# A change to a kernel

A Trainium2 kernel in raw Bass for eight cores. Each change is traced through the code before it is run; then its result is given, and at the end why.

## The inputs

From the reference program:

~~~python
kernel_name = 'mk_hybrid_d1_jaxref_r8_df8f11'
~~~

The reference program's inputs, by name, type and shape, before any split over the cores:

~~~text
L0_attn_a_x: float32 [4, 1024, 128]
L0_attn_a_w_qkv: float32 [128, 384]
L0_attn_a_w_out: float32 [128, 128]
L0_attn_a_b_out: float32 [128]
L0_attn_a_gamma: float32 [128]
L0_attn_a_beta: float32 [128]
L0_attn_b_norm_w: float32 [128]
L0_attn_b_skip_w: float32 [256, 128]
L0_attn_b_in_w: float32 [256, 128]
L0_attn_b_conv_w: float32 [256, 1, 4]
L0_attn_b_conv_b: float32 [256]
L0_attn_b_wd1: float32 [64, 256]
L0_attn_b_wd2: float32 [256, 64]
L0_attn_b_wd2_b: float32 [256]
L0_attn_b_wb: float32 [16, 256]
L0_attn_b_wc: float32 [16, 256]
L0_attn_b_A_log: float32 [256, 16]
L0_attn_b_W_D: float32 [256]
L0_attn_b_out_w: float32 [128, 256]
L0_ffn_w_router: float32 [128, 8]
L0_ffn_fc1_w: float32 [8, 128, 256]
L0_ffn_fc2_w: float32 [8, 128, 128]
L0_ffn_gate_w: float32 [128, 256]
L0_ffn_up_w: float32 [128, 256]
L0_ffn_down_w: float32 [256, 128]
~~~

## The kernel

This version passes the check below. Parts that the changes do not touch are left out, as marked.

~~~python
from contextlib import ExitStack
import concourse.bass as bass
from concourse import mybir
F32 = mybir.dt.float32
F32R = mybir.dt.float32r
BF16 = mybir.dt.bfloat16
ALU = mybir.AluOpType
ACT = mybir.ActivationFunctionType
AX_X = mybir.AxisListType.X
CORES = 8
BATCHES, S, D = 4, 1024, 128
P = 128
TB = S // P
HALF = S // 2
HALVES = S // HALF
CT = HALF // P
H, HD = 16, 8
HG = 4
GROUPS = H // HG
STRIP = P // HG
TERMS = STRIP // HD
E, TOPK, I = 8, 2, 128
NE = E + 2
PARTS = 3
ME, MN, MR, MC = 256, 16, 64, 4
# ... lines 26 to 29 left out
KERN_EPS = 1e-6
SCALE = float(HD) ** -0.5
VW = HD + 1
class Names:
    pass
class Chain:
    def __init__(self, sem):
        self.sem, self.n = sem, 0
    def did(self, ins):
        ins.then_inc(self.sem, 1)
        self.n += 1
    def wait(self, eng):
        eng.wait_ge(self.sem, self.n)
class Tokens:
    def __init__(self, nc, ctx, name):
        sb = lambda n, s: ctx.enter_context(nc.sbuf_tensor(f"{name}_{n}", s, F32))
        sem = lambda n: ctx.enter_context(nc.semaphore(f"{name}_{n}"))
        self.stats, self.moments = sb("stats", [P, TB, 6]), sb("moments", [P, TB, 2])
        self.var_eps, self.rstd = sb("var_eps", [P, TB]), sb("rstd", [P, TB])
        self.var_ready, self.rstd_ready = sem("var_ready"), sem("rstd_ready")
        self.step = Chain(sem("steps"))
    def take(self, dve, tiles, src):
        for t in tiles:
            self.step.did(dve.bn_stats(self.stats[:, t], src(t)))
        self.step.wait(dve)
        for t in tiles:
            self.step.did(dve.bn_aggr(self.moments[:, t], self.stats[:, t]))
        self.step.wait(dve)
        r = slice(tiles[0], tiles[-1] + 1)
        dve.tensor_scalar(self.var_eps[:, r], self.moments[:, r, 1], LN_EPS, None, ALU.add).then_inc(self.var_ready, 1)
    def root(self, pool, k, n, tiles):
        r = slice(tiles[0], tiles[-1] + 1)
        pool.wait_ge(self.var_ready, n + 1)
        pool.tensor_tensor(self.rstd[:, r], self.var_eps[:, r], k.minus_half[:, r], ALU.pow).then_inc(self.rstd_ready, 1)
    def norm(self, dve, t, out, src):
        return dve.tensor_scalar(out, src, self.moments[:, t, 0:1], self.rstd[:, t:t + 1], ALU.subtract, ALU.mult)
# ... lines 66 to 71 stand in the diff
ACT_EXTRA = 12
FIRST_CHUNK = dict(turn_heads=35, heads_out=37, project_heads=40, out_sum=41, out_stats=42, out_scale=43, in_stats=46,
                   in_norm=49, turn_xn=50, xn_out=51, xn_low=51, route=52, compare=52, rank=54, take=57, tanh=57,
                   shares=59, turn_parts=60, parts_out=61)
ON_DVE = "out_sum", "out_stats", "out_scale", "in_stats", "in_norm", "xn_low", "compare", "rank", "take", "shares"
HALF_SETS = {2: (True, False, True, False), 3: (True, False, True, True), 4: (True, True, True, True), 1: (False, False, True, False)}
HALVES_ON_ACT = {2: 1, 4: 3, 9: 1, 13: 3, 14: 3, 16: 3, 22: 3, 27: 3, 31: 3, 32: 3, 36: 1, 38: 3, 40: 3, 41: 3, 42: 3,
                 44: 4, 47: 4, 48: 3, 49: 3, 53: 4, 54: 3, 56: 3, 57: 3, 58: 3, 59: 3, 63: 3}
ON_ACT = [on for m in range(STEPS) for on in HALF_SETS[HALVES_ON_ACT.get(m, 2)]]
PLACE = [sum(ON_ACT[v] == ON_ACT[q] for v in range(q)) for q in range(2 * PAIRS)]
FIRST = ("k", 0, 0), ("q", 0, 0)
COMPACT = ("k", 1), ("k", 0), ("q", 0), ("q", 1)
COMPACT_AT = None, 0, 1, 9
STRIP_TERMS = {"k": ((0, 2), (1, 3)), "q": ((0, 1), (2, 3))}
# ... lines 86 to 93 stand in the diff
            tasks[m] = ("first", stage)
    return tasks
def attention(nc, k, a, ff):
    with ExitStack() as ctx:
        sb = lambda n, s, d=F32: ctx.enter_context(nc.sbuf_tensor("att_" + n, s, d))
        pb = lambda n, w: ctx.enter_context(nc.psum_tensor("att_" + n, [P, w], F32))
        sem = lambda n: ctx.enter_context(nc.semaphore("att_" + n))
        tokens = Tokens(nc, ctx, "att_in")
        w_qk = {"q": sb("w_q", [P, GROUPS, P]), "k": sb("w_k", [P, GROUPS, P])}
        w_v = sb("w_v", [P, D])
        low_rows = sb("low_rows", [P, 4])
        xn, xnT = k.xn, sb("xnT", [P, S])
        high = sb("high", [P, 2, HALF], F32R)
# ... lines 107 to 116 stand in the diff
        weights_loaded, rows_loaded = sem("weights_loaded"), sem("rows_loaded")
        xn_ready, xn_turned, xnT_ready = sem("xn_ready"), sem("xn_turned"), sem("xnT_ready")
        projected, high_ready, first_split = sem("projected"), sem("high_ready"), sem("first_split")
        strips_loaded = [sem(f"strips_loaded{n}") for n in range(len(SPREAD_SETS))]
        v_projected, v_ready = sem("v_projected"), sem("v_ready")
        scored, act_relu, dve_relu, valued = sem("scored"), sem("act_relu"), sem("dve_relu"), sem("valued")
        o_copied, o_turned, o_steps, o_done = sem("o_copied"), sem("o_turned"), sem("o_steps"), sem("o_done")
        block = ctx.enter_context(nc.Block())
        ff.psX = ff.psY = psM
        halves = [slice(h * HALF, (h + 1) * HALF) for h in range(HALVES)]
        tiles = [list(range(h * CT, (h + 1) * CT)) for h in range(HALVES)]
        tasks = misc_tasks()
        weights_total, rows_total = 3 * 16, HG * TERMS * 16
        first_place = scores[1][:, 0:HALF], scores[1][:, HALF:]
        low_of = {"k": 0, "q": 1}
        v_place = (psO[:, :], scores[2][:, 0:HALF])
        def wait_relu(eng, q):
            eng.wait_ge(act_relu if ON_ACT[q] else dve_relu, PLACE[q] + 1)
        def wait_split(eng, which, g, half):
            if (which, g, half) in FIRST:
                eng.wait_ge(first_split, FIRST.index((which, g, half)) + 1)
            else:
                spread = [(COMPACT.index((which, half)), g) in spreads for spreads in SPREAD_SETS].index(True)
                eng.wait_ge(strips_loaded[spread], len(SPREAD_SETS[spread]) * TERMS * 16)
        @block.sync
        def _(sp):
            for h in range(HALVES):
                src = a["x"][halves[h]].rearrange("(t p) d -> p t d", p=P)
                sp.dma_start(k.x[:, tiles[h][0]:tiles[h][-1] + 1], src).then_inc(k.x_loaded[h], 16)
            for j in range(HG):
                for term in range(TERMS):
                    rows = a["low_rows"][j * STRIP + term * HD:j * STRIP + (term + 1) * HD]
                    sp.dma_start(low_rows[j * STRIP + term:(j + 1) * STRIP:TERMS], rows).then_inc(rows_loaded, 16)
            sp.wait_ge(weights_loaded, weights_total)
            def spread_strips(n, g, spread):
                which, half = COMPACT[n]
                heads = slice(g * STRIP, (g + 1) * STRIP)
                for part, ready in enumerate((high_ready, first_split)):
                    sp.wait_ge(ready, len(FIRST) + n + 1)
                    for term in STRIP_TERMS[which][part]:
                        sp.dma_start(qk[which][term::TERMS, g, halves[half]].bitcast(F32),
                                     two_terms[heads, n, part].bitcast(F32)).then_inc(strips_loaded[spread], 16)
            for spread, spreads in enumerate(SPREAD_SETS):
                if spread == len(SPREAD_SETS) - 1:
                    for dst, name in ((k.b_out, "b_out"), (k.gamma, "gamma"), (k.beta, "beta"), (k.before, "before")):
                        sp.dma_start(dst[:, :], a[name].broadcast_to([P, a[name].shape[1]])).then_inc(k.consts_loaded, 16)
                    k.load_ffn_weights(sp)
                for n, g in spreads:
                    spread_strips(n, g, spread)
# ... lines 166 to 172 stand in the diff
            tokens.root(pool, k, 1, tiles[1])
            def split_weight(n):
                wide, (w_high, w_low) = k.ffn_split[n]
                pool.tensor_copy(w_high, wide).then_inc(k.w_high_ready, 1)
                pool.wait_ge(k.w_high_ready, n + 1)
                pool.tensor_tensor(w_low, wide, w_high.bitcast(F32), ALU.subtract).then_inc(k.w_low_ready, 1)
            def spread_parts():
                pool.wait_ge(k.ident_loaded, 16)
                pool.tensor_copy(k.ident_b[:, :], k.ident[:, :]).then_inc(k.spread_ready, 1)
                pool.wait_ge(k.consts_loaded, k.consts_total)
                pool.tensor_copy(k.spread[:, :, :], k.part_rows[:, :].unsqueeze(2).broadcast_to([P, E, P])).then_inc(k.spread_ready, 1)
            pool.wait_ge(weights_loaded, weights_total)
            for which in "kq":
                once = w_qk[which][:, :, :].rearrange("p g (j r) -> p g j r", j=HG)[:, :, :, 0:HD]
                pool.tensor_copy(w_heads[which][:, :].rearrange("p (g j r) -> p g j r", g=GROUPS, j=HG), once).then_inc(ones_set, 1)
            pool.wait_ge(k.consts_loaded, k.consts_total)
            pool.wait_ge(xn_turned, HALVES)
            over = lambda v: v[:, :].unsqueeze(1).broadcast_to([P, TB, D])
            pool.tensor_tensor(k.xn[:, :, :], xn[:, :, :], over(k.b_out), ALU.add).then_inc(k.xn_kept, 1)
            pool.tensor_tensor(k.x[:, :, :], k.x[:, :, :], over(k.beta), ALU.add).then_inc(k.beta_added, 1)
            spread_parts()
            pool.wait_ge(k.ffn_weights_loaded, k.ffn_weights_total)
            for piece in range(len(k.ffn_split)):
                split_weight(piece)
            pool.wait_ge(k.ssm_weights_loaded, k.ssm_weights_total)
            for t in range(MC):
                pool.tensor_tensor(k.conv_w[:, t], k.in_w[:, :], k.conv_w[:, t], ALU.mult).then_inc(k.made_ready, 1)
            pool.tensor_tensor(k.w_d_diag[:, :, :], k.ident[:, :].unsqueeze(1).broadcast_to([P, MT, P]),
                               k.w_d[:, :].unsqueeze(2).broadcast_to([P, MT, P]), ALU.mult).then_inc(k.w_d_ready, 1)
            pool.wait_ge(k.exp_a, 1)
            pool.tensor_scalar(k.neg_a[:, :, :], k.neg_a[:, :, :], -1.0, 1.0, ALU.mult, ALU.mult).then_inc(k.neg_a_ready, 1)
            ff.zero_parts(pool)
            for stage in ff.pool_stages:
                ff.pool_stages[stage](pool, 0)
        @block.scalar
        def _(act):
            act.dma_start(k.ident[:, :], a["ident"]).then_inc(k.ident_loaded, 16)
            act.dma_start(k.minus_half[:, :], a["minus_half"]).then_inc(k.half_loaded, 16)
# ... lines 211 to 219 stand in the diff
                act.wait_ge(scored, q + 1)
                if u >= W_RING:
# ... lines 222 to 228 stand in the diff
            for h in range(HALVES):
                act.wait_ge(xn_turned, h + 1)
                act.copy(xnT[:, halves[h]], scores[0][:, halves[h]]).then_inc(xnT_ready, 1)
            def compact_high(n):
                act.wait_ge(projected, len(FIRST) + n + 1)
                act.copy(two_terms[:, n, 0], psM[:, :]).then_inc(high_ready, 1)
            for n in range(len(FIRST)):
                act.wait_ge(projected, n + 1)
                act.copy(high[:, n], first_place[n]).then_inc(high_ready, 1)
            compact_high(0)
            v_out(0)
            v_out(1)
            for m in range(STEPS + 1):
# ... lines 242 to 249 stand in the diff
                kind, *what = tasks.get(m - 1, ("",))
                if kind == "compact":
                    compact_high(COMPACT.index(tuple(what)))
                for stage in ff.act_stages:
                    if FIRST_CHUNK[stage] == m:
                        ff.act_stages[stage](act, 0)
                if m == STEPS - 3:
                    act.preload_act_table_set("silu_and_others")
        @block.vector
        def _(dve):
            dve.memset(k.low[LOW:LOW + 1, :], 1.0).then_inc(k.zeroed, 1)
            x_tile = lambda t: k.x[:, t]
            def norm(h):
                dve.wait_ge(tokens.rstd_ready, h + 1)
                for t in tiles[h]:
                    tokens.norm(dve, t, xn[:, t], k.x[:, t]).then_inc(xn_ready, 1)
            for h in range(HALVES):
                dve.wait_ge(k.x_loaded[h], 16)
                tokens.take(dve, tiles[h], x_tile)
            norm(0)
            norm(1)
            dve.wait_ge(weights_loaded, weights_total)
            for which, g, _ in FIRST:
                terms = w_qk[which][:, g].rearrange("p (j t c) -> p j c t", j=HG, t=TERMS)
                dve.tensor_copy(w_first[which][:, :].rearrange("p (j c t) -> p j c t", j=HG, t=TERMS), terms).then_inc(xn_ready, 1)
            dve.wait_ge(rows_loaded, rows_total)
            def split(n):
                which, g, half = FIRST[n]
                low = 2 + low_of[which]
                dve.wait_ge(high_ready, n + 1)
                dve.scalar_tensor_tensor(out=qk[which][:, g, halves[half]], in0=high[:, n].bitcast(F32),
                                         scalar=low_rows[:, low:low + 1], in1=first_place[n],
                                         op0=ALU.mult, op1=ALU.add).then_inc(first_split, 1)
            def compact_low(n):
                dve.wait_ge(high_ready, len(FIRST) + n + 1)
                dve.tensor_tensor(two_terms[:, n, 1], psM[:, :], two_terms[:, n, 0].bitcast(F32), ALU.subtract).then_inc(first_split, 1)
            for n in range(len(FIRST)):
                split(n)
            compact_low(0)
            def relu(q):
                u, j = divmod(q, 2)
                dve.wait_ge(scored, q + 1)
                if u >= W_RING:
                    dve.wait_ge(valued, (u - W_RING) // 2 + 1)
                dve.tensor_scalar(w[:, u % W_RING, j], scores[u % RING][:, halves[j]], SCALE, 0.0,
                                  ALU.mult, ALU.max).then_inc(dve_relu, 1)
            step = Chain(o_steps)
# ... lines 297 to 310 stand in the diff
                        relu(q)
                kind, *what = tasks.get(m - 1, ("",))
                if kind == "turn":
                    normalise(*what)
                if kind == "compact":
                    compact_low(COMPACT.index(tuple(what)))
# ... lines 317 to 330 stand in the diff
                    mm = pe.matmul(v_place[h][:, j * P:(j + 1) * P], xnT[:, (h * CT + j) * P:(h * CT + j + 1) * P], w_v[:, :], start=True, stop=True)
                mm.then_inc(v_projected, 1)
            pe.wait_ge(ones_set, 1)
            ones = v_in[:, 0:CT, 0:P]
            for _ in range(WARM_START):
                pe.matmul(psO[:, :], ones[:, 0], ones, start=True, stop=True)
            pe.wait_ge(k.ident_loaded, 16)
            for h in range(HALVES):
                pe.wait_ge(xn_ready, (h + 1) * CT)
                for t in tiles[h]:
                    mm = pe.transpose(scores[0][:, t * P:(t + 1) * P], xn[:, t], k.ident[:, :])
                mm.then_inc(xn_turned, 1)
            pe.wait_ge(weights_loaded, weights_total)
            for n, (which, g, half) in enumerate(FIRST):
                pe.wait_ge(xnT_ready, half + 1)
                project(which, g, half, first_place[n]).then_inc(projected, 1)
            pe.wait_ge(xnT_ready, HALVES)
            project_heads(*COMPACT[0]).then_inc(projected, 1)
            for h in range(HALVES):
                project_v(h)
            def score(m):
                half, g, kt = m // (GROUPS * TB), m // TB % GROUPS, m % TB
                wait_split(pe, "q", g, half)
                wait_split(pe, "k", g, kt // CT)
                for pair in range(2):
                    u = 2 * m + pair
                    if u == 0:
                        pe.wait_ge(xnT_ready, HALVES)
                    elif u == 1:
                        pe.wait_ge(first_split, len(FIRST))
                    elif u < RING:
                        pe.wait_ge(v_ready, HALVES)
                    for j in range(2):
                        if u >= RING:
                            wait_relu(pe, 2 * (u - RING) + j)
                        r = slice((2 * pair + j) * STRIP, (2 * pair + j + 1) * STRIP)
                        pe.matmul(scores[u % RING][:, halves[j]], qk["k"][r, g, kt * P:(kt + 1) * P],
# ... lines 368 to 381 stand in the diff
                for t in range(CT):
                    mm = pe.transpose(psM[:, t * P:(t + 1) * P], oT[:, b % 2, t * P:(t + 1) * P], k.ident[:, :])
                mm.then_inc(o_turned, 1)
            release = {"turn_heads": (ff.headsT_ready, 1), "project_heads": (ff.y_taken, 1), "turn_xn": (ff.xn_low_ready, 1),
                       "route": (ff.logit_taken, 1), "turn_parts": (ff.partsT_ready, 1)}
            score(0)
            free, turned = (first_split, len(FIRST) + 1), 0
            for m in range(STEPS):
                if m + 1 < STEPS:
                    score(m + 1)
                if m in tasks:
                    pe.wait_ge(*free)
                    kind, *which = tasks[m]
                    if kind == "compact":
                        project_heads(*which).then_inc(projected, 1)
                        free = first_split, len(FIRST) + COMPACT.index(tuple(which)) + 1
# ... lines 398 to 404 stand in the diff
                        ff.pe_stages[which[0]](pe, 0)
# ... lines 406 to 412 stand in the diff
RING_H = 3
NEXT = dict(turn_heads=-1, heads_out=-1, project_heads=-1, out_sum=0, out_stats=0, out_scale=0, out_root=0, add_normed=1,
            in_stats=2, in_root=2, in_norm=3, turn_xn=3, xn_out=4, xn_low=4, route=4, compare=5, rank=6, take=7,
            tanh=8, shares=8, turn_parts=8, parts_out=9)
class Experts:
    def __init__(self, nc, k, ctx, name, first_tile, chunks, after_attention):
        sb = lambda n, s, d=F32: ctx.enter_context(nc.sbuf_tensor(name + "_" + n, s, d))
        sem = lambda n: ctx.enter_context(nc.semaphore(name + "_" + n))
        self.nc, self.k, self.name, self.first_tile, self.chunks, self.after_attention = nc, k, name, first_tile, chunks, after_attention
        self.in_tokens = Tokens(nc, ctx, name + "_in")
        self.xn = sb("xn", [P, CT, D])
        self.xnT = [sb("xnT_" + n, [P, chunks, HALF], F32R) for n in ("high", "low")]
        self.logit, self.rank, self.taken, self.taken_logit = (sb(n, [P, CT, E]) for n in ("logit", "rank", "taken", "taken_logit"))
        self.above, self.equal = sb("above", [P, CT, E, E]), sb("equal", [P, CT, E, E])
        self.logit_sum = sb("logit_sum", [P, CT])
        self.margin, self.half_tanh, self.share, self.rest = (sb(n, [P, CT, E]) for n in ("margin", "half_tanh", "share", "rest"))
        self.parts, self.partsT = sb("parts", [P, CT, P], BF16), sb("partsT", [P, chunks, HALF], BF16)
        self.parts_zeroed, self.step = sem("parts_zeroed"), Chain(sem("steps"))
        self.xn_ready, self.xn_turned, self.xnT_ready, self.xn_low_ready = sem("xn_ready"), sem("xn_turned"), sem("xnT_ready"), sem("xn_low_ready")
        self.routed, self.logit_taken, self.margin_ready, self.tanh_ready = sem("routed"), sem("logit_taken"), sem("margin_ready"), sem("tanh_ready")
        self.parts_ready, self.parts_turned, self.partsT_ready = sem("parts_ready"), sem("parts_turned"), sem("partsT_ready")
        self.pe_stages = {"turn_xn": self.turn_xn, "route": self.route, "turn_parts": self.turn_parts}
        self.act_stages = {"xn_out": self.xn_out, "tanh": self.tanh, "parts_out": self.parts_out}
        self.dve_stages = {"in_stats": self.in_stats, "in_norm": self.in_norm, "xn_low": self.xn_low, "compare": self.compare,
                           "rank": self.rank_experts, "take": self.take_experts, "shares": self.split_shares}
        self.pool_stages = {"in_root": self.in_root}
        if after_attention:
            self.out_tokens = Tokens(nc, ctx, name + "_out")
            self.headsT, self.y, self.yn = sb("headsT", [P, HALF]), sb("y", [P, CT, D]), sb("yn", [P, CT, D])
            self.heads_turned, self.headsT_ready, self.heads_projected = sem("heads_turned"), sem("headsT_ready"), sem("heads_projected")
# ... lines 443 to 457 left out
    def add_normed(self, pool, c):
# ... lines 459 to 461 left out
        for j, t in enumerate(self.tiles(c)):
            pool.tensor_scalar(yn[:, j], yn[:, j], self.out_tokens.rstd[:, t:t + 1], 1.0, ALU.mult, ALU.mult).then_inc(self.yn_ready, 1)
        pool.wait_ge(self.yn_ready, (c + 1) * CT)
        pool.wait_ge(self.k.beta_added, 1)
        pool.tensor_tensor(x, x, yn[:, :, :], ALU.add).then_inc(self.x_added, 1)
# ... lines 467 to 478 left out
    def out_sum(self, dve, c):
        dve.wait_ge(self.k.xn_kept, 1)
        dve.wait_ge(self.heads_projected, c + 1)
        dve.tensor_tensor(self.y[:, :, :], self.psY[:, :].rearrange("p (t d) -> p t d", d=D), self.chunk(self.k.xn, c), ALU.add).then_inc(self.y_taken, 1)
# ... lines 483 to 485 left out
    def out_scale(self, dve, c):
# ... lines 487 to 489 left out
        for j, t in enumerate(self.tiles(c)):
            dve.scalar_tensor_tensor(out=self.yn[:, j], in0=self.y[:, j], scalar=self.out_tokens.moments[:, t, 0:1], in1=self.k.gamma[:, :],
                                     op0=ALU.subtract, op1=ALU.mult).then_inc(self.scaled_ready, 1)
# ... lines 493 to 505 left out
    def compare(self, dve, c):
# ... lines 507 to 509 left out
        of = self.logit[:, :, :].unsqueeze(3).broadcast_to([P, CT, E, E])
        other = self.logit[:, :, :].unsqueeze(2).broadcast_to([P, CT, E, E])
        self.step.did(dve.tensor_tensor(self.above[:, :, :, :], other, of, ALU.is_gt))
        self.step.did(dve.tensor_tensor(self.equal[:, :, :, :], other, of, ALU.is_equal))
    def rank_experts(self, dve, c):
        above, equal, step = self.above[:, :, :, :], self.equal[:, :, :, :], self.step
        before = self.k.before[:, :].rearrange("p (a b) -> p a b", a=E).unsqueeze(1).broadcast_to([P, CT, E, E])
        dve.wait_ge(self.k.consts_loaded, self.k.consts_total)
        step.wait(dve)
        step.did(dve.tensor_tensor(equal, equal, before, ALU.mult))
        step.wait(dve)
        step.did(dve.tensor_tensor(above, above, equal, ALU.add))
        step.wait(dve)
        step.did(dve.tensor_reduce(self.rank[:, :, :], above, AX_X, ALU.add))
    def take_experts(self, dve, c):
        step = self.step
        step.wait(dve)
        step.did(dve.tensor_scalar(self.taken[:, :, :], self.rank[:, :, :], TOPK - 0.5, None, ALU.is_lt))
        step.wait(dve)
        step.did(dve.tensor_tensor(self.taken_logit[:, :, :], self.logit[:, :, :], self.taken[:, :, :], ALU.mult))
        step.wait(dve)
        step.did(dve.tensor_reduce(self.logit_sum[:, :], self.taken_logit[:, :, :], AX_X, ALU.add))
        step.wait(dve)
        dve.scalar_tensor_tensor(out=self.margin[:, :, :], in0=self.logit_sum[:, :].unsqueeze(2).broadcast_to([P, CT, E]),
                                 scalar=-0.5, in1=self.logit[:, :, :], op0=ALU.mult, op1=ALU.add).then_inc(self.margin_ready, 1)
    def split_shares(self, dve, c):
        step, share, rest, parts = self.step, self.share[:, :, :], self.rest[:, :, :], self.parts
        dve.wait_ge(self.parts_zeroed, 1)
        dve.wait_ge(self.tanh_ready, c + 1)
        step.did(dve.tensor_scalar(share, self.half_tanh[:, :, :], 0.5, 0.5, ALU.mult, ALU.add))
        step.wait(dve)
        step.did(dve.tensor_tensor(share, share, self.taken[:, :, :], ALU.mult))
# ... lines 542 to 544 left out
        step.did(dve.tensor_copy(parts[:, :, 0:E], share))
        step.wait(dve)
        step.did(dve.tensor_tensor(rest, share, parts[:, :, 0:E], ALU.subtract))
        step.wait(dve)
        step.did(dve.tensor_copy(parts[:, :, E:2 * E], rest))
# ... lines 550 to 555 left out
    def turn_heads(self, pe, c):
        if c:
            pe.wait_ge(self.partsT_ready, c)
        for j, t in enumerate(self.tiles(c)):
            mm = pe.transpose(self.psX[:, j * P:(j + 1) * P], self.k.heads[:, t], self.k.ident[:, :])
# ... lines 561 to 595 left out
    def run(self, first_done, out=None, beside=None):
        nc, k, chunks, after_attention = self.nc, self.k, self.chunks, self.after_attention
        with ExitStack() as ctx:
            sb = lambda n, s, d=F32: ctx.enter_context(nc.sbuf_tensor(self.name + "_" + n, s, d))
            pb = lambda n: ctx.enter_context(nc.psum_tensor(self.name + "_" + n, [P, HALF], F32))
            sem = lambda n: ctx.enter_context(nc.semaphore(self.name + "_" + n))
# ... lines 602 to 605 left out
            psC, psO = pb("psC"), pb("psO")
# ... lines 607 to 610 left out
            o_copied, o_turned, o_added = sem("o_copied"), sem("o_turned"), sem("o_added")
# ... lines 612 to 635 left out
            def ahead(c, s, by):
                n = c * NE + s + by
                return divmod(n, NE) if n < chunks * NE else None
# ... lines 639 to 675 left out
            def _(act):
# ... lines 677 to 690 left out
                def body(c, s):
# ... lines 692 to 696 left out
                    if s == NE - 1:
# ... lines 698 to 700 left out
                        for cols, _ in parts_of(c, s):
                            act.copy(oT[:, cols], psO[:, cols]).then_inc(o_copied, 1)
# ... lines 703 to 714 left out
            def _(dve):
                def hide(c, s):
                    n = c * NE + s
                    for cols, more in parts_of(c, s):
                        dve.wait_ge(silu_ready, n + 1 + more)
                        if s >= SHARED:
                            m = c * E + s - SHARED
                            dve.wait_ge(c_ready, m + 1)
                            dve.tensor_tensor(silu[:, s % 2, cols], silu[:, s % 2, cols], psC[:, cols], ALU.mult).then_inc(shared_out, 1)
# ... lines 724 to 727 left out
                        dve.tensor_tensor(hidden[:, n % RING_H, cols], silu[:, s % 2, cols], psG[s % 2][:, cols], ALU.mult).then_inc(hidden_ready, 1)
                def body(c, s):
# ... lines 730 to 733 left out
                    if s == NE - 1:
                        if LAST_LOW_ON_DVE and c == chunks - 1:
                            low_out(dve, c, s)
                        for cols, more in parts_of(c, s):
                            x = self.chunk(k.x, c)[:, cols.start // P:cols.stop // P]
                            dve.wait_ge(o_turned, c + 1 + more)
                            dve.tensor_tensor(x, x, out_place(c, more)[:, cols].rearrange("p (t d) -> p t d", d=D), ALU.add).then_inc(o_added, 1)
# ... lines 741 to 755 left out
            def _(pe):
                pe.wait_ge(k.w_low_ready, len(k.ffn_split))
                pe.wait_ge(k.spread_ready, 2)
                def up(c, s):
# ... lines 760 to 763 left out
                    x = [half[:, c] for half in self.xnT]
# ... lines 765 to 773 left out
                def down(c, s):
                    n, e = c * NE + s, ORDER[s]
                    if s == 0 and c:
                        pe.wait_ge(o_copied, c)
                    for cols, more in parts_of(c, s):
                        pe.wait_ge(high_ready, n + 1 + more)
                        pe.matmul(psO[:, cols], w2[0][:, e], hidden_high[:, n % RING_H, cols], start=(s == 0), stop=False)
                        pe.matmul(psO[:, cols], w2[1][:, e], hidden_high[:, n % RING_H, cols], start=False, stop=False)
                        pe.wait_ge(*low_signal(c, s, more))
                        pe.matmul(psO[:, cols], w2[0][:, e], hidden_low[:, n % RING_H, cols], start=False, stop=(s == NE - 1 and cols.stop == HALF)).then_inc(down_done, 1)
                def turn_out(c):
# ... lines 785 to 787 left out
                    for cols, more in parts_of(c, NE - 1):
                        pe.wait_ge(o_copied, c + 1 + more)
# ... lines 790 to 824 left out
PAD = 4
# ... lines 826 to 848 left out
AT_DECAY = dict(normalise=2, xT_out=3, channels_out=16, low_out=17, magnitude=20, soften=21, columns=26, dx_out=33)
SPREAD_AT = ("first", "first", "turn", "convolve", "lower")
CONVOLVE_AT = 1, 3, 5, 7
AT_UNIT = dict(make_delta=11, feed_own=14, store=10, residual=21)
class StateSpace:
    BESIDE = dict(take=0, root=1, normalise=1, turn=2, xT_out=3, convolve0=3, convolve1=4,
                  channels0=5, channels1=5, lower=5, low_out=6, raise_z=6, magnitude=7, soften=8, make_delta=8, suffix=9)
    def __init__(self, nc, k, ctx, experts):
        sb = lambda n, s, d=F32: ctx.enter_context(nc.sbuf_tensor("ssm_" + n, s, d))
        sem = lambda n: ctx.enter_context(nc.semaphore("ssm_" + n))
        self.nc, self.k, self.experts = nc, k, experts
        self.stats, self.moments = sb("stats", [P, TB, 6]), sb("moments", [P, TB, 2])
        self.squares, self.roots, self.neg_mean = sb("squares", [P, 2, TB]), sb("roots", [P, 2, TB]), sb("neg_mean", [P, TB])
        self.shift = sb("shift", [P, TB])
# ... lines 863 to 866 left out
        self.step = Chain(sem("steps"))
        self.squares_ready, self.roots_ready, self.xr_ready = sem("squares_ready"), sem("roots_ready"), sem("xr_ready")
        self.turned, self.xT_ready, self.halo_ready = sem("turned"), sem("xT_ready"), sem("halo_ready")
# ... lines 870 to 879 left out
    def take(self, dve, h):
        step, r, var = self.step, self.rows[h], self.moments[:, self.rows[h], 1]
        for t in self.tiles[h]:
            step.did(dve.bn_stats(self.stats[:, t], self.k.x[:, t]))
        step.wait(dve)
        for t in self.tiles[h]:
            step.did(dve.bn_aggr(self.moments[:, t], self.stats[:, t]))
        step.wait(dve)
        dve.tensor_scalar(self.squares[:, 0, r], var, LN_EPS, None, ALU.add).then_inc(self.squares_ready, 1)
        dve.tensor_scalar(self.squares[:, 1, r], var, 1.0 + LN_EPS, LN_EPS * LN_EPS, ALU.mult, ALU.add).then_inc(self.squares_ready, 1)
        dve.tensor_scalar(self.neg_mean[:, r], self.moments[:, r, 0], -1.0, None, ALU.mult).then_inc(self.squares_ready, 1)
    def root(self, pool, h):
        r = self.rows[h]
        pool.wait_ge(self.squares_ready, 3 * (h + 1))
        half = self.k.minus_half[:, :].rearrange("p (a t) -> p a t", a=2)
        pool.tensor_tensor(self.roots[:, :, r], self.squares[:, :, r], half, ALU.pow).then_inc(self.roots_ready, 1)
    def normalise_own(self, act, h):
        act.wait_ge(self.roots_ready, HALVES + 1)
        act.wait_ge(self.turned, h)
# ... lines 899 to 901 left out
    def scaled(self, pool, out, t, root):
        return pool.tensor_scalar(out, self.k.x[:, t], self.neg_mean[:, t:t + 1], self.roots[:, root, t:t + 1], ALU.add, ALU.mult)
    def normalise(self, pool, h):
        pool.wait_ge(self.roots_ready, h + 1)
        if h:
            pool.wait_ge(self.turned, h)
        for j, t in enumerate(self.tiles[h]):
            self.scaled(pool, self.xr[:, j], t, 1).then_inc(self.xr_ready, 1)
    def turn(self, pe, h, psT):
        pe.wait_ge(self.xr_ready, (h + 1) * CT)
        for j in range(CT):
            mm = pe.transpose(psT[:, j * P:(j + 1) * P], self.xr[:, j], self.k.ident[:, :])
        mm.then_inc(self.turned, 1)
    def xT_out(self, act, h, psT):
        act.wait_ge(self.turned, h + 1)
        act.mul(self.xT[:, h, PAD:], psT[:, :], self.k.norm_w[:, 0:1]).then_inc(self.xT_ready, 1)
    def convolve(self, pe, h, e, psC):
# ... lines 919 to 921 left out
        for t in range(MC):
            first = PAD + 1 - MC + t
            mm = pe.matmul(psC[:, :], self.k.conv_w[:, t, e * P:(e + 1) * P], self.xT[:, h, first:first + HALF], start=(t == 0), stop=(t == MC - 1))
        mm.then_inc(self.conv_done, 1)
    def convolve_tap(self, pe, h, t, psC):
# ... lines 927 to 929 left out
        first = PAD + 1 - MC + t
        for e in range(MT):
            mm = pe.matmul(psC[e][:, :], self.k.conv_w[:, t, e * P:(e + 1) * P], self.xT[:, h, first:first + HALF], start=(t == 0), stop=(t == MC - 1))
# ... lines 933 to 949 left out
    def load_b(self, sp, i):
        h, n = UNITS[i]
        row = FEED_PLACE[i] % ROWS
        sp.dma_start(self.b_all[:, row], self.k.bc_rows[n:n + 1, self.halves[h]].broadcast_to([P, HALF])).then_inc(self.b_loaded[row], 16)
# ... lines 954 to 969 left out
    def make_delta(self, dve, h, psZ):
        dve.wait_ge(self.soft_ready, (h + 1) * SOFT_STEPS)
        for e in range(MT):
            dve.scalar_tensor_tensor(out=self.delta[:, e, self.halves[h]], in0=psZ[e][:, :], scalar=0.0, in1=self.soft[:, e],
                                     op0=ALU.max, op1=ALU.add).then_inc(self.delta_ready, 1)
    def add_up(self, dve):
        first = self.halves[0]
        dve.wait_ge(self.suffix_set, 1 + MT)
        for e in range(MT):
            dve.wait_ge(self.delta_ready, e + 1)
            later = self.delta[:, e, first]
            dve.tensor_tensor_scan(self.suffix[:, e, HALF - 2::-1], self.one[:, 0:1].broadcast_to([P, HALF - 1]), later[:, HALF - 1:0:-1],
                                   0.0, ALU.mult, ALU.add).then_inc(self.suffix_ready, 1)
            dve.scalar_tensor_tensor(out=self.dx[:, e, first], in0=self.delta[:, e, first], scalar=self.k.keep[:, 0:1],
                                     in1=self.xs[:, e, first], op0=ALU.mult, op1=ALU.mult).then_inc(self.dx_ready, 1)
    def feed_on_pool(self, pool, i):
# ... lines 986 to 988 left out
        b = self.b_all[:, place % ROWS].unsqueeze(1).broadcast_to([P, MT, HALF])
        pool.tensor_tensor(self.feed[:, i % SSM_RING], self.dx[:, :, cols], b, ALU.mult).then_inc(self.pool_feed, 1)
    def feed_own(self, dve):
        cols = self.halves[HALVES - 1]
        for e in range(MT):
            dve.wait_ge(self.delta_ready, (HALVES - 1) * MT + e + 1)
            dve.tensor_tensor(self.dx[:, e, cols], self.delta[:, e, cols], self.xs[:, e, cols], ALU.mult).then_inc(self.dx_ready, 1)
    def at(self, eng, name, s):
# ... lines 997 to 1011 left out
        if name == "pool":
            if "root" in here:
                self.root(eng, 0)
            if "normalise" in here:
                self.normalise(eng, 0)
        if name == "pe":
            if "turn" in here:
                eng.wait_ge(ff.partsT_ready, ff.chunks)
                self.turn(eng, 0, psX)
# ... lines 1021 to 1048 left out
    def run(self):
        nc, k, xs, xT, halves = self.nc, self.k, self.xs, self.xT, self.halves
        delta, dx, feed, suffix = self.delta, self.dx, self.feed, self.suffix
        with ExitStack() as ctx:
            sb = lambda n, s, d=F32: ctx.enter_context(nc.sbuf_tensor("ssm_" + n, s, d))
            pb = lambda n: ctx.enter_context(nc.psum_tensor("ssm_" + n, [P, HALF], F32))
            sem = lambda n: ctx.enter_context(nc.semaphore("ssm_" + n))
# ... lines 1056 to 1094 left out
            def feed_on_dve(dve, i):
# ... lines 1096 to 1101 left out
                b = bank[:, :].unsqueeze(1).broadcast_to([P, MT, HALF])
                dve.tensor_tensor(feed[:, i % SSM_RING], dx[:, :, halves[h]], b, ALU.mult).then_inc(dve_feed, 1)
# ... lines 1104 to 1107 left out
            def multiply_out(pool, n):
# ... lines 1109 to 1113 left out
                c = c_all[:, n % ROWS].unsqueeze(1).broadcast_to([P, MT, HALF])
                pool.tensor_tensor(part_place(n), state[:, OWN_AT[n] % SSM_RING], c, ALU.mult).then_inc(pool_out, 1)
            @block.sync
            def _(sp):
# ... lines 1118 to 1120 left out
                def load_c(n):
                    if n >= ROWS:
                        wait_out(sp, n - ROWS)
                    sp.dma_start(c_all[:, n % ROWS], k.bc_rows[MN + n:MN + n + 1, halves[own]].broadcast_to([P, HALF])).then_inc(c_loaded[n % ROWS], 16)
# ... lines 1125 to 1135 left out
            def _(pool):
# ... lines 1137 to 1139 left out
                pool.tensor_tensor(self.shift[:, r], self.neg_mean[:, r], self.roots[:, 1, r], ALU.mult).then_inc(self.roots_ready, 1)
                def residual():
# ... lines 1142 to 1145 left out
                    pool.tensor_tensor(own_x, own_x, resid[:, :, :], ALU.add).then_inc(resid_added, 1)
# ... lines 1147 to 1156 left out
            def _(act):
                def decay(j):
                    i, e = divmod(j, MT)
# ... lines 1160 to 1180 left out
                for j in range(len(UNITS) * MT):
                    if j == AT_DECAY["normalise"]:
# ... lines 1183 to 1212 left out
            def _(dve):
# ... lines 1214 to 1216 left out
                def shrink(i):
                    n = UNITS[i][1]
                    for e in range(MT):
                        j = i * MT + e
                        dve.wait_ge(decay_ready, j + 1)
                        dve.scalar_tensor_tensor(out=feed[:, i % SSM_RING, e], in0=decay_place(i, e)[0], scalar=1.0, in1=feed[:, i % SSM_RING, e],
                                                 op0=ALU.mult, op1=ALU.mult, accum_out=carry[:, n, e:e + 1]).then_inc(walked, 1)
                def scan(i):
                    n = UNITS[i][1]
                    for e in range(MT):
# ... lines 1227 to 1234 left out
                        dve.tensor_tensor_scan(state[:, i % SSM_RING, e], decay_place(i, e)[0], made, carry[:, n, e:e + 1], ALU.mult, ALU.add).then_inc(walked, 1)
                        if not OUT_ON_POOL[n]:
                            dve.wait_ge(walked, j + 1)
                            dve.wait_ge(c_loaded[n % ROWS], (n // ROWS + 1) * 16)
                            dve.tensor_tensor(part_place(n)[:, e], state[:, i % SSM_RING, e], c_all[:, n % ROWS], ALU.mult).then_inc(dve_out, 1)
                self.take(dve, own)
                dve.wait_ge(self.xT_ready, 1)
                dve.tensor_scalar(xT[:, own, 0:PAD], xT[:, 0, HALF:], k.keep[:, 0:1], None, ALU.mult).then_inc(self.halo_ready, 1)
# ... lines 1243 to 1257 left out
                for e in range(MT):
                    dve.wait_ge(gate_ready, e + 1)
                    dve.wait_ge(y_summed, e + 1)
                    dve.tensor_tensor(y[:, e], psY[e][:, :], gate[:, e], ALU.mult).then_inc(y_ready, 1)
                dve.wait_ge(resid_added, 1)
                for e in range(MT):
# ... lines 1264 to 1266 left out
                    dve.tensor_tensor(own_x, own_x, psOut[e][:, :].rearrange("p (t d) -> p t d", d=D), ALU.add).then_inc(out_added, 1)
            @block.tensor
            def _(pe):
                def spread_row(row, h, out):
                    pe.matmul(out[:, :], k.ident[0:LOW, row:row + 1].broadcast_to([LOW, P]), k.low[0:LOW, halves[h]],
# ... lines 1272 to 1308 left out
                early_spreads("first")
                for _ in range(WARM_OWN):
                    pe.matmul(psX[1][:, :], k.ident_b[:, :], k.spread[:, 0:HALF // P], start=True, stop=True)
                early_spreads("turn")
                self.turn(pe, own, psT)
# ... lines 1314 to 1362 left out
def build_program(nc, a, out):
    with ExitStack() as ctx:
        sb = lambda n, s, d=F32: ctx.enter_context(nc.sbuf_tensor(n, s, d))
        sem = lambda n: ctx.enter_context(nc.semaphore(n))
        k = Names()
        k.x, k.xn, k.heads = (sb(n, [P, TB, D]) for n in ("x", "xn", "heads"))
# ... lines 1369 to 1371 left out
        k.minus_half = sb("minus_half", [P, TB])
        k.before = sb("before", [P, E * E])
# ... lines 1374 to 1393 left out
        def load_weights(early):
# ... lines 1395 to 1410 left out
            def load_ssm_weights(sp):
                tiles = lambda name: a[name].rearrange("(t p) c -> p t c", p=P)
                sp.wait_ge(k.zeroed, 2)
                for dst, src in ((k.norm_w[:, :], a["norm_w"]), (k.skip_w[:, :], a["skip_w"]), (k.in_w[:, :], a["in_w"]),
                                 (k.conv_w[:, :, :], a["conv_w"].unsqueeze(0).broadcast_to([P, MC, ME])),
# ... lines 1416 to 1431 left out
def layout(inp):
    import numpy as np
    g = {n.replace("L0_attn_a_", "a_").replace("L0_attn_b_", "b_").replace("L0_ffn_", "f_"): np.asarray(v) for n, v in inp.items()}
    qkv = g["a_w_qkv"].reshape(D, H, 3, HD)
    strips = lambda w: np.tile(w[:, :, None, :], (1, 1, TERMS, 1)).reshape(D, GROUPS, P)
# ... lines 1437 to 1446 left out
    term = np.arange(P) % STRIP // HD
# ... lines 1448 to 1452 left out
    r["minus_half"] = np.full((P, TB), -0.5, np.float32)
    return {n: np.ascontiguousarray(v) for n, v in r.items()}
def own_inputs(x, c):
    import numpy as np
    first = c % HALVES == 0
    halves = x[c // HALVES].reshape(HALVES, HALF, D)
    return {
        "x": np.ascontiguousarray(halves[::-1] if first else halves).reshape(S, D),
        "keep": np.full((P, 1), 0.0 if first else 1.0, np.float32),
# ... lines 1462 to 1474 left out
~~~

## The check

Each version is built for the chip and then run in the instruction-level simulator with its race detector on. The run must end, and the outputs must be finite and agree with the reference within bounds. A version can fail by a data race, a semaphore race, a deadlock, NaN or inf, wrong values, a read of memory that it has not written, or a refusal by the build. The simulator fills memory that was never written with NaN and refuses most reads of bytes that still belong to an earlier tile. The race detector takes semaphore waits and drains, with what follows from them, as order. Queue order serves between TensorE's matmuls and transposes, except in the row-tile case below; on another engine it does not order a compute instruction's write after an earlier compute instruction's read, whatever the distance. It also counts as data races, when nothing orders them, two engines on one PSUM bank and 32-partition quadrant, reads included; two matmuls from different row tiles of one tiling mode into one bank and quadrant; and two Pool instructions in which different Q7 cores both read or both write the same 16 partitions, the cores being counted from each operand's start partition. A wait on an engine's compute instruction covers its earlier compute instructions. Most reads of SBUF or PSUM bytes last written under another tensor's name are refused, padding included.

## Change 1, to the kernel above

~~~diff
--- before.py
+++ after.py
@@ -66,6 +66,7 @@
 STEPS = HALVES * GROUPS * TB
 PAIRS = 2 * STEPS
 BLOCKS = HALVES * GROUPS
+BANKED = BLOCKS // 2
 RING = 3
 WARM_START = 8
 W_RING = 6
@@ -86,8 +87,8 @@
 SPREAD_SETS = ((0, 0),), ((0, 1), (1, 1), (2, 1)), ((1, 2), (2, 2), (0, 2)), ((1, 3), (2, 3), (0, 3)), ((3, 0), (3, 1), (3, 2), (3, 3))
 def misc_tasks():
     tasks = {m: ("compact", which, half) for (which, half), m in zip(COMPACT, COMPACT_AT) if m is not None}
-    for b in range(BLOCKS - 1):
-        tasks[(b + 1) * TB + (1 if b + 1 == GROUPS else 6)] = ("turn", b)
+    for b in range(BANKED - 1):
+        tasks[(b + 1) * 2 * TB + (1 if (b + 1) * 2 == GROUPS else 6)] = ("turn", b)
     for stage, m in FIRST_CHUNK.items():
         if stage in ("turn_heads", "project_heads", "turn_xn", "route", "turn_parts"):
             assert m not in tasks
@@ -107,10 +108,10 @@
         two_terms = sb("two_terms", [P, len(COMPACT), 2, HALF], F32R)
         w_heads, w_first = ({which: sb(f"w_{part}_{which}", [P, P]) for which in "qk"} for part in ("heads", "first"))
         qk = {"q": sb("q", [P, GROUPS, S], F32R), "k": sb("k", [P, GROUPS, S], F32R)}
-        v_in = sb("v_in", [P, TB, H * VW + STRIP - VW])
+        v_in = sb("v_in", [P, TB, (2 * H - 1) * VW + STRIP])
         w = sb("w", [P, W_RING, 2, HALF])
         oT = sb("oT", [P, 2, HALF])
-        den, inv_den = sb("den", [P, CT, HG]), sb("inv_den", [P, CT, HG])
+        den, inv_den = sb("den", [P, CT, HG, 2]), sb("inv_den", [P, CT, HG, 2])
         scores = [pb(f"scores{j}", 2 * HALF) for j in range(RING)]
         psO, psM = pb("psO", HALF), pb("psM", HALF)
         ones_set = sem("ones_set")
@@ -166,7 +167,10 @@
             k.load_ssm_weights(sp)
         @block.gpsimd
         def _(pool):
-            pool.memset(v_in[:, :, :], 1.0).then_inc(ones_set, 1)
+            pool.memset(v_in[:, :, :], 0.0).then_inc(ones_set, 1)
+            pool.wait_ge(ones_set, 1)
+            own_columns = v_in[:, :, 0:2 * H * VW].rearrange("p t (h c) -> p t h c", c=2 * VW)
+            pool.memset(own_columns[:, :, :, HD:VW], 1.0).then_inc(ones_set, 1)
             pool.memset(k.wd2[:, :], 0.0).then_inc(k.zeroed, 1)
             pool.wait_ge(k.half_loaded, 16)
             tokens.root(pool, k, 0, tiles[0])
@@ -211,9 +215,9 @@
             for dst, name in ((w_qk["k"][:, :, :], "w_k"), (w_qk["q"][:, :, :], "w_q"), (w_v[:, :], "w_v")):
                 act.dma_start(dst, a[name]).then_inc(weights_loaded, 16)
             def v_out(h):
-                act.wait_ge(ones_set, 1)
+                act.wait_ge(ones_set, 2)
                 act.wait_ge(v_projected, h + 1)
-                out = v_in[:, h * CT:(h + 1) * CT, 0:H * VW].rearrange("p t (h c) -> p t h c", c=VW)[:, :, :, 0:HD]
+                out = v_in[:, h * CT:(h + 1) * CT, 0:2 * H * VW].rearrange("p t (h c) -> p t h c", c=2 * VW)[:, :, :, 0:HD]
                 act.copy(out, v_place[h].rearrange("p (t h d) -> p t h d", t=CT, d=HD)).then_inc(v_ready, 1)
             def relu(q):
                 u, j = divmod(q, 2)
@@ -222,7 +226,7 @@
                     act.wait_ge(valued, (u - W_RING) // 2 + 1)
                 act.activation(w[:, u % W_RING, j], scores[u % RING][:, halves[j]], ACT.Relu, scale=SCALE).then_inc(act_relu, 1)
             def o_out(b):
-                act.wait_ge(valued, (b + 1) * TB)
+                act.wait_ge(valued, (b + 1) * 2 * TB)
                 if b >= 2:
                     act.wait_ge(o_turned, b - 1)
                 act.copy(oT[:, b % 2], psO[:, :]).then_inc(o_copied, 1)
@@ -242,8 +246,8 @@
                 for q in range(4 * m, 4 * m + 4):
                     if q < 2 * PAIRS and ON_ACT[q]:
                         relu(q)
-                if m and m % TB == 0:
-                    o_out(m // TB - 1)
+                if m and m % (2 * TB) == 0:
+                    o_out(m // (2 * TB) - 1)
                 if m == STEPS // 2 + 4:
                     act.wait_ge(k.ssm_weights_loaded, k.ssm_weights_total)
                     act.activation(k.neg_a[:, :, :], k.a_log[:, :, :], ACT.Exp).then_inc(k.exp_a, 1)
@@ -297,14 +301,15 @@
             def normalise(b):
                 t = psM[:, :].rearrange("p (t h c) -> p t h c", t=CT, h=HG)
                 dve.wait_ge(o_turned, b + 1)
-                step.did(dve.tensor_scalar(den[:, :, :], t[:, :, :, HD], KERN_EPS, None, ALU.add))
+                step.did(dve.tensor_scalar(den[:, :, :, :], t[:, :, :, HD:2 * VW:VW], KERN_EPS, None, ALU.add))
                 step.wait(dve)
-                step.did(dve.reciprocal(inv_den[:, :, :], den[:, :, :]))
+                step.did(dve.reciprocal(inv_den[:, :, :, :], den[:, :, :, :]))
                 step.wait(dve)
-                half, g = b // GROUPS, b % GROUPS
-                out = k.heads[:, half * CT:(half + 1) * CT, g * HG * HD:(g + 1) * HG * HD].rearrange("p t (h d) -> p t h d", d=HD)
-                dve.tensor_tensor(out, t[:, :, :, 0:HD], inv_den[:, :, :].unsqueeze(3).broadcast_to([P, CT, HG, HD]),
-                                  ALU.mult).then_inc(o_done, 1)
+                for odd in range(2):
+                    half, g = divmod(2 * b + odd, GROUPS)
+                    out = k.heads[:, half * CT:(half + 1) * CT, g * HG * HD:(g + 1) * HG * HD].rearrange("p t (h d) -> p t h d", d=HD)
+                    dve.tensor_tensor(out, t[:, :, :, odd * VW:odd * VW + HD], inv_den[:, :, :, odd].unsqueeze(3).broadcast_to([P, CT, HG, HD]),
+                                      ALU.mult).then_inc(o_done, 1)
             for m in range(STEPS + 1):
                 for q in range(4 * m, 4 * m + 4):
                     if q < 2 * PAIRS and not ON_ACT[q]:
@@ -317,14 +322,14 @@
                 for stage in ff.dve_stages:
                     if FIRST_CHUNK[stage] == m:
                         ff.dve_stages[stage](dve, 0)
-            normalise(BLOCKS - 1)
+            normalise(BANKED - 1)
         @block.tensor
         def _(pe):
             def project(which, g, half, out):
                 pe.wait_ge(xn_ready, TB + 1 + [at[0] for at in FIRST].index(which))
                 return pe.matmul(out, w_first[which][:, :], xnT[:, halves[half]], start=True, stop=True)
             def project_heads(which, half):
-                pe.wait_ge(ones_set, 3)
+                pe.wait_ge(ones_set, 4)
                 return pe.matmul(psM[:, :], w_heads[which][:, :], xnT[:, halves[half]], start=True, stop=True)
             def project_v(h):
                 for j in range(CT):
@@ -368,14 +373,15 @@
                                   qk["q"][r, g, halves[half]], start=True, stop=True).then_inc(scored, 1)
             def values(m):
                 g, kt, b = m // TB % GROUPS, m % TB, m // TB
-                if kt == 0:
+                if kt == 0 and g % 2 == 0:
                     pe.wait_ge(v_ready, HALVES)
                     if b:
-                        pe.wait_ge(o_copied, b)
+                        pe.wait_ge(o_copied, b // 2)
                 for j in range(HG):
                     wait_relu(pe, 4 * m + j)
-                    mm = pe.matmul(psO[j * STRIP:(j + 1) * STRIP, :], v_in[:, kt, (g * HG + j) * VW:(g * HG + j) * VW + STRIP], w[:, (2 * m + j // 2) % W_RING, j % 2],
-                                   start=(kt == 0), stop=(kt == TB - 1))
+                    first = (2 * (g * HG + j) - g % 2) * VW
+                    mm = pe.matmul(psO[j * STRIP:(j + 1) * STRIP, :], v_in[:, kt, first:first + STRIP], w[:, (2 * m + j // 2) % W_RING, j % 2],
+                                   start=(kt == 0 and g % 2 == 0), stop=(kt == TB - 1 and g % 2 == 1))
                 mm.then_inc(valued, 1)
             def turn(b):
                 pe.wait_ge(o_copied, b + 1)
@@ -398,7 +404,7 @@
                     elif kind == "turn":
                         turn(*which)
                         turned += 1
-                        free = o_done, turned
+                        free = o_done, 2 * turned
                     else:
                         if which[0] == "turn_heads":
                             pe.wait_ge(o_done, GROUPS)
@@ -406,7 +412,7 @@
                         free = release[which[0]]
                 values(m)
             pe.wait_ge(*free)
-            turn(BLOCKS - 1)
+            turn(BANKED - 1)
 ORDER = tuple(range(E, NE)) + tuple(range(E))
 SHARED = NE - E
 WARM, WARM_LOW = 18, 7
~~~

### Trace

**Step 1. The hunks in order.**
- `BANKED = BLOCKS // 2`: 8 blocks become 4 banked pairs.
- `misc_tasks`: three turn tasks inside the loop, with new keys.
- Buffers: `v_in` is [P, 8, 311] instead of 167 wide; `den` and `inv_den` gain a last axis of 2.
- Pool: `v_in` is zeroed, Pool waits, and a second memset writes 1.0 in one column per head. `ones_set` gains an increment.
- ACT `v_out`: waits `ones_set` 2 and writes at pitch 18.
- ACT `o_out`: `valued` counts in steps of 16, and the call comes every 16 steps.
- DVE `normalise`: two denominators per head strip, two writes to `k.heads`, two `o_done` increments.
- PE: `project_heads` waits `ones_set` 4. `values` gets new column offsets, start and stop flags and an `o_copied` wait. `free` and the final turn change.

**Step 2. Turn keys.** For b = 0, 1, 2 the keys are 16+6=22, 32+1=33 and 48+6=54. COMPACT_AT uses 0, 1 and 9; the PE stages use 35, 40, 50, 52 and 60. `rank=54` is a DVE stage, so it does not enter `tasks`. `assert m not in tasks` holds.

**Step 3. Column layout of `v_in`.** Head h owns columns 18h..18h+8, with zeros in 18h+9..18h+17. For even g, `first` = 18h. Output rows 0..8 are the head, rows 9..17 get zeros, and rows 18..31 hold a neighbour's values that are not used. For odd g, `first` = 18h-9. Rows 0..8 then read columns 18h-9..18h-1, the previous head's zeros, and rows 9..17 read the head. The highest start is head 15 with g=3: 261, ending at 293, inside 311. Head 4, the lowest odd case, starts at 63. The sums land in separate rows and add only zeros to each other.

**Step 4. Accumulation flags.** m=0 (g=0, kt=0) has start true on each of the four 32-partition strips. m=8 (g=1, kt=0) has start false, so the bits set by m=0..7 make it add. m=15 has stop true. m=16 starts again. The Trainium skill's PSUM page says a matmul with `first_mm` clears the whole bank on the quadrants it writes; each strip is its own quadrant, so the four starts do not clear each other. The new start at m=16 waits `o_copied` b//2 = 1, the copy of pair 0. m=32 waits 2 and m=48 waits 3. The accumulation is sound.

**Step 5. Copy and turn counts.** At ACT m=16, `o_out(0)` waits `valued` 16, given by values(15), which PE issues at its step 15. At m=32 it is `o_out(1)` with 32. At m=64 it is `o_out(3)`, waiting 64 and `o_turned` 2; turns 0 and 1 were issued at PE steps 22 and 33. Turn(1) at PE step 33 waits `o_copied` 2, already needed by values(32). `turn_heads` at 35 waits `o_done` 4. normalise(0) at DVE m=23 and normalise(1) at m=34 give 2+2 = 4. The next `free` is `(o_done, 2 * turned)`, again 2 per turn. No cycle shows here.

**Step 6. `normalise` operands.** `t` is [P, 4, 4, 32]. The slice `HD:2 * VW:VW` is 8:18:9, columns 8 and 17, so it gives shape [P,4,4,2], matching `den`. For odd=1 the values are columns 9..16. b=1, odd=1 gives divmod(3,4) = (0,3). b=2, odd=0 gives (1,0). Only one input is in PSUM; the output is in SBUF. The operand shapes agree and the engine may take them.

**Step 7. `ones_set` increments.** Pool's first memset gives 1 and the second gives 2. The two `w_heads` copies give 3 and 4. `project_heads` waits 4, which now covers both copies. `v_out` waits 2, so ACT's writes to columns 0..7 of each head follow both memsets. Pool waits on its own first memset before the second, so those two writes are ordered.

**Step 8. Who else reads `v_in`?** PE has one reader that the diff leaves alone:
`pe.wait_ge(ones_set, 1)`
`ones = v_in[:, 0:CT, 0:P]`
`pe.matmul(psO[:, :], ones[:, 0], ones, start=True, stop=True)`, eight times.
Formerly the single memset made value 1 mean that `v_in` was final until `v_out`. Value 1 now means only that the zeroing is done. Does anything keep Pool's second memset away from these reads? Pool runs
`pool.wait_ge(ones_set, 1)`
`pool.memset(own_columns[:, :, :, HD:VW], 1.0).then_inc(ones_set, 1)`.
That is the same wait at the same value as PE's. Both engines are released by the first memset. PE does not wait for 2 before the warm matmuls, and Pool waits on nothing from PE.

**Step 9. Do the bytes really meet?** Pool writes, for t=0..7, column 18h+8: 8, 26, 44, 62, 80, 98, 116, 134 and so on, on all 128 partitions. The warm matmul's moving operand reads t=0..3, columns 0..127, and its stationary operand reads t=0, columns 0..127. Columns 8 to 116 (seven of them) in each of four tiles are both written and read. The printed lines between the PE wait and the matmuls hold no other wait. `WARM_START = 8`, so the loop is not empty. A wait somewhere earlier on PE could help only if it covered the second memset, and the first place that does so indirectly is `v_ready` or `project_heads`, both issued later than the warm matmuls. The overview page of the Trainium skill says engines run independently and synchronise only through semaphores. The pair is therefore unordered on every schedule.

**Step 10. Does a harmless result matter?** The warm products go to `psO` and are overwritten by later `start=True` matmuls, so values 0 or 1 there change no output. The check counts the unordered access itself, so the discarded result does not close it.

**Step 11. Remaining places.** `v_in` grows by 144·8·4 = 4608 bytes per partition and the two denominator buffers by 64 bytes each. The total cannot be formed from the printed lines. The first memset covers every column of `v_in`, padding included, so no unwritten byte is read. `psO` as `v_place[0]` is read by `v_out(0)` before `v_ready`, which values(0) awaits.

**Step 12. Weighing.** The arithmetic, flags and counts of the banked layout hold. The one fault is the warm matmuls' read of `v_in` under `ones_set` 1 while Pool's second memset writes seven of those columns per tile. It comes at the start of the kernel and does not depend on the schedule. The forecast is a reported data race between Pool's write and PE's read.

Verdict before the run: it fails with a data race (chance of passing: 4 in 100).

### Result

The version failed with a data race.

~~~text
RaceCondition: Single-core race (core 0)
WRITE(att_v_in) without proper synchronization with prior op READ(att_v_in) which is PE instruction #8, but this WRITE is only synchronized with PE instructions through #0.
Prior Instruction I-1220 :  PE Matmult out=[dt.float32@att_psO_set:[[512, 128], [1, 512]]] in=[dt.float32@att_v_in_set:[[2488, 128], [311, 4], [1, 128]], dt.float32@att_v_in_set:[[2488, 128], [1, 128]]] start_tensor_calc=True stop_tensor_calc=True tile_size=(128, 128) tile_position=(0, 0) 
Current Instruction I-186 :  PL Memset wait:S[att_ones_set]>=1 out=[dt.float32@att_v_in_set+8:[[2488, 128], [311, 8], [18, 16]]] mode=Const constant=1065353216  update:S[att_ones_set]++1
~~~

## Trying a fix

Steps 8 and 9 found this. The READ is PE's I-1220, a warm matmul over 4 tiles and 128 columns of `v_in`; the WRITE is Pool's I-186, the memset from column 8 at step 18. PE must wait for `ones_set` 2.

~~~diff
--- before.py
+++ after.py
@@ -336,5 +336,5 @@
                     mm = pe.matmul(v_place[h][:, j * P:(j + 1) * P], xnT[:, (h * CT + j) * P:(h * CT + j + 1) * P], w_v[:, :], start=True, stop=True)
                 mm.then_inc(v_projected, 1)
-            pe.wait_ge(ones_set, 1)
+            pe.wait_ge(ones_set, 2)
             ones = v_in[:, 0:CT, 0:P]
             for _ in range(WARM_START):
~~~

Count 2 comes only from Pool's second memset, so the warm reads follow both writes. Pool needs nothing from PE before that increment: ahead of it stands only the wait on its own first memset. No deadlock arises, and `v_out` still follows the warm matmuls through `v_projected`. Counts 3 and 4 stay with the `w_heads` copies. The remaining risk is a second fault in unprinted lines; the printed counts of the banked layout hold. Chance of passing: 88 in 100.

The patched version passed the check.

The run confirms that one line closes the race and that no second fault stood behind it under the check; the patched version was not run on a chip. The patch cures the fault. It gives up only the overlap of the warm matmuls with Pool's second memset, and the banked layout stays whole. Apart from Pool's own wait for 1, the other waiters printed, `v_out` at 2 and `project_heads` at 4, already had their new counts.

## Why change 1 failed

The rule comes from the check and the message: a write and a read of the same bytes on two engines need a semaphore path between them, in one direction or the other. Here Pool's second memset and the warm matmuls both waited only for `ones_set` 1, so neither was ordered before the other. In the base kernel `ones_set` 1 meant that the only memset was complete, and ACT's later writes to `v_in` followed the warm reads through `v_projected`.

On a chip the reads would return 0.0 or 1.0, and the products in `psO` are overwritten by `start=True` matmuls before anything reads them, so by the code only the checker objects (not run).

The trace in hindsight. The forecast of a data race was right, and steps 8 and 9 decided it. One statement in step 9 is false: "the first place that does so indirectly is `v_ready` or `project_heads`". The first is `pe.wait_ge(xn_ready, (h + 1) * CT)`, directly before the transposes. `norm` raises it only after `rstd_ready`, which Pool gives in `tokens.root`, behind the second memset. That wait also follows the warm loop, so the race stands. The patched version's pass bears out steps 3 to 7 as far as the check reaches: strip layout, start flags, `o_copied`, `o_done` and turn counts. It also settles step 11's space total, which rested on left-out lines.

To carry over. When one initialising write is split into two with one increment each, recheck every waiter on that semaphore, including warm-up matmuls whose results are discarded. Where a waiter goes on to touch bytes that the second write also writes, raise its count to that write, unless another path already orders the two accesses one way or the other. Pool's own wait for 1 ahead of its second memset is right as it stands.
